# A change to a kernel

A Trainium2 kernel in raw Bass. Each change is traced through the code before it is run; then its result is given, and at the end why.

## The inputs

From the reference program:

~~~python
kernel_name = 'mk_vit_tower_d2_tok_img1024_r4_a0db8c'
~~~

The reference program's inputs, by name, type and shape:

~~~text
x: float32 [16, 3, 96, 96]
L0_tok_W_lin: float32 [256, 768]
L0_tok_b_lin: float32 [256]
L0_tok_class_token: float32 [1, 1, 256]
L0_tok_position_embeddings: float32 [1, 37, 256]
L0_attn_norm1_w: float32 [256]
L0_attn_norm2_w: float32 [256]
L0_attn_g_wq: float32 [256, 256]
L0_attn_g_kv_down: float32 [256, 64]
L0_attn_g_k_up: float32 [64, 64]
L0_attn_g_v_up: float32 [64, 64]
L0_attn_g_wo: float32 [256, 256]
L0_attn_l_wq: float32 [256, 256]
L0_attn_l_wk: float32 [256, 64]
L0_attn_l_wv: float32 [256, 64]
L0_attn_l_wo: float32 [256, 256]
L0_ffn_gate_w: float32 [32, 256]
L0_ffn_gate_bias: float32 [32]
L0_ffn_expert_gate: float32 [32, 128, 256]
L0_ffn_expert_up: float32 [32, 128, 256]
L0_ffn_expert_down: float32 [32, 256, 128]
L0_ffn_shared_gate: float32 [256, 256]
L0_ffn_shared_up: float32 [256, 256]
L0_ffn_shared_down: float32 [256, 256]
L1_attn_qkv_w: float32 [768, 256]
L1_attn_qkv_b: float32 [768]
L1_attn_out_w: float32 [256, 256]
L1_attn_out_b: float32 [256]
L1_ffn_w1: float32 [1024, 256]
L1_ffn_b1: float32 [1024]
L1_ffn_w2: float32 [256, 1024]
L1_ffn_b2: float32 [256]
~~~

## The kernel

This version passes the check below. Parts that the changes do not touch are left out, as marked.

~~~python
from contextlib import ExitStack
import concourse.bass as bass
from concourse import mybir
B = 16
PATCH, GRID = 16, 6
S = GRID * GRID + 1
T = B * S
D = 256
P = 128
C = D // P
KT = 3 * PATCH * PATCH // P
HEADS, KVH, HD = 16, 4, 16
LAT = 64
HALF = T // 2
# ... lines 15 to 18 left out
TP = 640
# ... lines 20 to 23 left out
EXPERTS, TOPK, GROUPS, PER_GROUP = 32, 8, 4, 8
SHARED = 2
UNITS = EXPERTS + SHARED
INNER = 128
EW = 3 * D
# ... lines 29 to 35 stand in the diff
BUSY = ((7, (0, 4, 14)), (0, (5, 0, 10)), (3, (5, 0, 8)), (7, (6, 4, 14)), (3, (5, 4, 10)))
LEAD = 3
ATTENTION_BUSY = 5
QK_UNITS = ((0, 0), (1, 0), (2, 0), (2, 1), (0, 1), (1, 1))
# ... lines 40 to 45 left out
PROJ_BANKS = (4, 6, 2)
MEAN_BANKS = (0, 1, 3, 0, 1, 0)
QP, MIN_RANGE = 127.0, 1e-6
ROUND = 1.5 * 2.0 ** 23
# ... lines 50 to 56 left out
NCONST = _columns(CONST_COLS, [
    ("ident", P), ("mean", P), ("headmean", P), ("swap", P), ("ones", P), ("pairs", P), ("pair_ones", VP), ("minus_ident", S),
    ("cos_g", S), ("sin_g", S), ("cos_l", S), ("sin_l", S), ("onehot4", 4),
    ("tie", 16)])
NVEC = _columns(VEC_COLS, [
    ("pos", C * S), ("base", C * S), ("norm1", C), ("norm2", C), ("qkv_b", 6), ("out_b", C),
    ("b1", FC), ("b2", C), ("gate_bias", EXPERTS)])
NBF = P + S
def program(nc, x, w_lin, consts, consts_bf, vecs, g_wq, g_down, g_k, g_v, g_wo, l_wq, l_wk, l_wv, l_wo,
            gate_w, experts, qkv_w, out_w, w1, w2, weights, out):
    f32, f32r, bf16 = mybir.dt.float32, mybir.dt.float32r, mybir.dt.bfloat16
    ALU, ACT, AX = mybir.AluOpType, mybir.ActivationFunctionType, mybir.AxisListType
    with ExitStack() as ctx:
        def sb(name, shape, dt=f32):
            return ctx.enter_context(nc.sbuf_tensor(name, shape, dt))
        def sem(name):
            return ctx.enter_context(nc.semaphore(name))
# ... lines 74 to 76 left out
        hid = region[:, 0:FC * T].rearrange("p (c t) -> p c t", c=FC)
# ... lines 78 to 93 left out
        w2_sb = sb("w2_sb", [P, FC * D])
        w1q = sb("w1q", [P, C, FF], bf16)
        w2q = sb("w2q", [P, FC, D], bf16)
# ... lines 97 to 101 left out
        xn = sb("xn", [P, C, TP])
# ... lines 103 to 157 left out
                 [z[:].rearrange("p c t -> p (c t)") for z in (x0, sq)])]
        sg, gu, act = ra, rb, rt
        ah = sb("ah", [P, 2, HALF], f32r)
        al = sb("al", [P, 2, HALF], f32r)
# ... lines 162 to 169 stand in the diff
        b1s = sb("b1s", [P, FC])
        b2s = sb("b2s", [P, C])
        eps = sb("eps", [P, 4])
        spare = sb("spare", [P, 16])
        rc = sb("rc", [P, G4 * S])
        psum = ctx.enter_context(nc.psum_tensor("psum", [P, 8, 512], f32))
        ps = [psum[:, i, :] for i in range(8)]
        def const(name, rows=P):
            a, b = CONST_COLS[name]
            return cst[0:rows, a:b]
# ... lines 180 to 184 left out
        def half(hf):
            return slice(hf * HALF, (hf + 1) * HALF)
# ... lines 187 to 238 left out
        s_log = sem("router_logits_summed")
# ... lines 240 to 262 left out
        s_qvar = sem("last_query_variants_ready")
        s_obias = sem("value_bias_projected")
        s_sq_s = sem("row_scores_summed")
# ... lines 266 to 284 stand in the diff
        s_out = sem("result_stored")
        s_dve = sem("vector_step")
        s_act_own = sem("scalar_step")
# ... lines 288 to 299 left out
        def _(sp):
# ... lines 301 to 329 left out
            def spread_weights(i, row):
                sp.dma_start(wb[:, i, :], row.broadcast_to([P, T])).then_inc(s_wb[i], 16)
# ... lines 332 to 359 left out
        def _(pool):
# ... lines 361 to 363 left out
            nc.gpsimd.memset(xn[:, :, T:TP], 0.0).then_inc(s_init, 1)
# ... lines 365 to 367 left out
            def norm_weighted(n, weight, factor):
                src = x0 if n == 1 else xc
                for hf in range(2):
# ... lines 371 to 374 left out
                    for c in range(C):
                        ins = nc.gpsimd.tensor_scalar(xn[:, c, half(hf)], src[:, c, half(hf)],
                                                      weight[:, c:c + 1], -0.5 * factor, ALU.mult, ALU.mult)
                    ins.then_inc(s_xw, 1)
            def rope_sums(a):
                for u in range(NPROJ):
# ... lines 381 to 384 left out
                    nc.gpsimd.tensor_tensor(rt[:, u % 2, :], ra[:, u % 2, :], rb[:, u % 2, :], ALU.add)\
# ... lines 386 to 391 left out
            def link(ins):
                own[0] += 1
                ins.then_inc(s_pool_own, 1)
                pool.wait_ge(s_pool_own, own[0])
            def layer_norm_stream(hf):
                pool.wait_ge(s_ars, 2 + hf + 1)
                y, v, t = ars0[:, half(hf)], var[:, half(hf)], nt[:, half(hf)]
                link(nc.gpsimd.tensor_tensor(t, v, y, ALU.mult))
                link(nc.gpsimd.tensor_tensor(t, t, y, ALU.mult))
                link(nc.gpsimd.tensor_scalar(t, t, -0.5, 1.5, ALU.mult, ALU.add))
                link(nc.gpsimd.tensor_tensor(t, t, y, ALU.mult))
                nc.gpsimd.tensor_tensor(x0[:, :, half(hf)], xc[:, :, half(hf)],
                                        t.unsqueeze(1).broadcast_to([P, C, HALF]), ALU.mult).then_inc(s_x0s, 1)
# ... lines 405 to 412 left out
            for hf in range(2):
                for c in range(C):
                    ins = nc.gpsimd.tensor_tensor(h[:, c, half(hf)], h[:, c, half(hf)], x0[:, c, half(hf)], ALU.add)
# ... lines 416 to 428 left out
            def quantise_piece(k):
                w, wq_ = ((w1_sb, w1q), (w2_sb, w2q))[k // WPIECES]
                cols = slice(k % WPIECES * WPIECE, (k % WPIECES + 1) * WPIECE)
                nc.gpsimd.tensor_scalar(w[:, cols], w[:, cols], inv[:, k // WPIECES:k // WPIECES + 1], ROUND,
                                        ALU.mult, ALU.add).then_inc(s_wqt, 1)
                pool.wait_ge(s_wqt, k + 1)
                nc.gpsimd.tensor_scalar(wq_[:].rearrange("p c n -> p (c n)")[:, cols], w[:, cols], 1.0, -ROUND,
                                        ALU.mult, ALU.add).then_inc(s_wq, 1)
# ... lines 437 to 439 left out
            for u in range(NRING, UNITS):
                low_part(u, u % NRING)
                k = u - NRING
                if k == 0:
                    pool.wait_ge(s_sc, 1)
# ... lines 445 to 449 left out
            for p in range(PAIRS):
                pool.wait_ge(s_mx, p + 1)
                if p >= 2:
                    pool.wait_ge(s_s, 2 * PAIRS + p - 1)
# ... lines 454 to 466 stand in the diff
            def link(ins):
                own[0] += 1
                ins.then_inc(s_act_own, 1)
                act_e.wait_ge(s_act_own, own[0])
# ... lines 471 to 474 left out
            for k in range(KT):
# ... lines 476 to 479 left out
                nc.scalar.activation(pw_hi[i], w_lin_sb[:, k, :], ACT.Copy).then_inc(s_pwh, 1)
                for hf in range(2):
                    nc.scalar.activation(px_hi[i][:, half(hf)], patches[:, k, half(hf)], ACT.Copy).then_inc(s_pxh, 1)
# ... lines 483 to 489 left out
            def norm(n, mean=True, eps_at=0):
# ... lines 491 to 500 left out
                for hf in range(2):
                    act_e.wait_ge(s_var, 2 * n + hf + 1)
                    link(nc.scalar.activation(ars[:, half(hf)], ps[2 + hf][:, 0:HALF], ACT.Abs_reciprocal_sqrt,
                                              bias=eps[:, eps_at:eps_at + 1]))
                    nc.scalar.activation(nt[:, half(hf)], ars[:, half(hf)], ACT.Square).then_inc(s_ars, 1)
            def layer_norm_scale(hf):
                act_e.wait_ge(s_xn, hf + 1)
                nc.scalar.activation(var[:, half(hf)], ps[2 + hf][:, 0:HALF], ACT.Identity, bias=eps[:, 0:1])
                nc.scalar.activation(ars0[:, half(hf)], ps[2 + hf][:, 0:HALF], ACT.Abs_reciprocal_sqrt,
                                     bias=eps[:, 0:1]).then_inc(s_ars, 1)
            def latent_copied(hf):
                act_e.wait_ge(s_lat, hf + 1)
                nc.scalar.activation(latent[:, half(hf)], ps[2 + hf][0:LAT, 0:HALF], ACT.Copy).then_inc(s_latv, 1)
            def key_variants(a, hf):
                act_e.wait_ge(s_qk, a * NPROJ + QK_UNITS.index((2, hf)) + 1)
                if a == 1:
                    act_e.wait_ge(s_s, PAIRS)
                for g in range(ACT_VARIANTS):
                    ins = nc.scalar.activation(km[:, 0, g, half(hf)], sq[:, 0, half(hf)], ACT.Copy,
                                               scale=const("onehot4")[:, g:g + 1])
                ins.then_inc(s_km, 1)
            def qk_units(a):
                for u in range(NPROJ + 1):
# ... lines 524 to 528 left out
                    if u < NPROJ:
# ... lines 530 to 532 left out
                        nc.scalar.activation(qcopy[:, u % 2, :], ps[PROJ_BANKS[u % 3]][:, 0:HALF], ACT.Copy)\
# ... lines 534 to 536 left out
                    if u >= 1:
# ... lines 538 to 541 left out
                        nc.scalar.activation(rs[:, (u - 1) % 2, :], ps[MEAN_BANKS[u - 1]][:, 0:HALF],
                                             ACT.Abs_reciprocal_sqrt, bias=eps[:, 2:3]).then_inc(s_qars, 1)
# ... lines 544 to 548 left out
            def last_query_variants(hf):
                for c in range(C):
                    for g in range(4):
                        ins = nc.scalar.activation(qvar[hf][c][:, g, :], qt[:, c, half(hf)], ACT.Copy,
                                                   scale=const("onehot4")[:, g:g + 1])
# ... lines 554 to 562 left out
            def exponentials(a, p):
# ... lines 564 to 568 left out
                nc.scalar.activation(e[0:ROWS, p % 2, 0:EC].rearrange("p (k n) -> p k n", k=2),
                                     psum[0:ROWS, sb0:sb0 + 2, 0:HALFPOS * S], ACT.Exp,
                                     scale=HD ** -0.5 * (0.25 if a < 2 else 1.0)).then_inc(s_e, 1)
# ... lines 572 to 585 left out
            def high_part(u, i, r, reused=True):
# ... lines 587 to 590 left out
                nc.scalar.activation(wh[i], ring[i], ACT.Copy).then_inc(s_wsh, 1)
# ... lines 592 to 597 left out
            for hf in range(2):
                act_e.wait_ge(s_xn, 4 + hf + 1)
                nc.scalar.activation(xh[:, :, half(hf)], xn[:, :, half(hf)], ACT.Copy, scale=-0.5).then_inc(s_xh, 1)
            act_e.wait_ge(s_log, 1)
            nc.scalar.activation(sig[:].rearrange("p t n -> p (t n)"), ps[6][:, 0:TT * EXPERTS], ACT.Sigmoid, scale=-0.5)\
                .then_inc(s_sig, 1)
            load_table(ACT.Silu)
            def expert_unit(n, j, gate, bank=4):
                act_e.wait_ge(s_g, n + 1)
                nc.scalar.activation(gate, ps[bank][:, 0:HALF], ACT.Silu).then_inc(s_sg, 1)
                act_e.wait_ge(s_act, n + 1)
                nc.scalar.activation(ah[:, j, :], act[:, j, :], ACT.Copy).then_inc(s_ah, 1)
# ... lines 610 to 616 left out
            def silu(n, gate, bank):
                act_e.wait_ge(s_g, n + 1)
                nc.scalar.activation(gate, ps[bank][:, 0:HALF], ACT.Silu).then_inc(s_sg, 1)
            def rounded(n):
                act_e.wait_ge(s_act, n + 1)
                nc.scalar.activation(ah[:, n % 2, :], act[:, n % 2, :], ACT.Copy).then_inc(s_ah, 1)
# ... lines 623 to 645 left out
            for hf in range(2):
                nc.scalar.activation(h[:, 0, half(hf)], ps[hf][:, 0:HALF], ACT.Copy).then_inc(s_h, 1)
            norm(3)
            load_table(ACT.Exp)
            for hf in range(2):
                for c in range(C):
                    act_e.wait_ge(s_qkps, 4 * hf + c + 1)
                    nc.scalar.activation(qt[:, c, half(hf)], ps[4 + 2 * c + hf][:, 0:HALF], ACT.Identity,
                                         bias=vector("qkv_b")[:, c:c + 1], scale=-0.5).then_inc(s_qkev, 1)
# ... lines 655 to 657 left out
            for b in range(4):
# ... lines 659 to 661 left out
                for j in range(2):
                    rows = slice(64 * j, 64 * j + S)
                    ins = nc.scalar.activation(v16[rows, 4 * b:4 * b + 4, :, j, :],
                                               ps[VALUE_BANKS[b]][rows, :].rearrange("p (i h d) -> p i h d", i=4, h=HEADS // 2),
                                               ACT.Copy, scale=-0.5)
                ins.then_inc(s_v, 1)
            for p in range(1, PAIRS):
# ... lines 669 to 680 stand in the diff
                    .then_inc(s_hs, 1)
            for hf in range(2):
                act_e.wait_ge(s_fin, 2 * hf + 2)
                act_e.dma_start(out[:, 1, half(hf)], x0[:, 1, half(hf)]).then_inc(s_out, 16)
        @block.vector
        def _(dve):
            own = [0]
            def link(ins):
                own[0] += 1
                ins.then_inc(s_dve, 1)
                dve.wait_ge(s_dve, own[0])
            def bc(ap, dims):
                return ap.broadcast_to(dims)
# ... lines 694 to 699 left out
            def norm_apply(n, count, eps_at=0):
                for hf in range(2):
                    dve.wait_ge(s_ars, count + hf + 1)
                    t, y = nt[:, half(hf)], ars[:, half(hf)]
                    link(nc.vector.scalar_tensor_tensor(t, ps[2 + hf][:, 0:HALF], eps[:, eps_at:eps_at + 1], t,
                                                        ALU.add, ALU.mult))
                    link(nc.vector.scalar_tensor_tensor(t, t, -3.0, y, ALU.add, ALU.mult))
                    if n < 2:
                        dve.wait_ge(s_xw, 2 * n + hf + 1)
                    nc.vector.tensor_tensor(xn[:, :, half(hf)], (xn if n < 2 else xc)[:, :, half(hf)],
# ... lines 710 to 722 stand in the diff
                names = (("cos_g", "sin_g"), ("cos_l", "sin_l"))[a]
                cos, sin = (bc(const(x).unsqueeze(1), [P, HB, S]) for x in names)
                def images(ap):
                    return ap.rearrange("p (b s) -> p b s", s=S)
                for u in range(NPROJ + 1):
# ... lines 728 to 737 left out
                    if u >= 1:
# ... lines 739 to 741 left out
                        link(nc.vector.scalar_tensor_tensor(t, t, eps[:, 2:3], rs2[:, k, :], ALU.add, ALU.mult))
# ... lines 743 to 745 left out
                        ins = nc.vector.scalar_tensor_tensor(dst, t, -3.0, rt[:, k, :], ALU.add, ALU.mult)
                        ins.then_inc(s_qk, 1)
                    if u >= 2 and QK_UNITS[u - 2][0] == 2:
                        hf = QK_UNITS[u - 2][1]
                        for g in range(ACT_VARIANTS, 4):
                            ins = nc.vector.tensor_scalar(km[:, 0, g, half(hf)], sq[:, 0, half(hf)],
                                                          const("onehot4")[:, g:g + 1], None, ALU.mult)
                        ins.then_inc(s_kmv, 1)
            def normalise_grouped(a, p):
                n = a * PAIRS + p
                dve.wait_ge(s_o, n + 1)
                bank = ps[p % 2]
                if n >= 1:
                    dve.wait_ge(s_on, n)
                link(nc.vector.reciprocal(rc[:], bank[:, G4 * S:2 * G4 * S]))
                nc.vector.tensor_tensor(ot4[:, :, 2 * p * S:2 * (p + 1) * S].rearrange("p c (b s) -> p b c s", b=2),
                                        bank[:, 0:G4 * S].rearrange("p (b c s) -> p b c s", b=2, c=C),
                                        rc[:].rearrange("p (b c s) -> p b c s", b=2, c=C), ALU.mult).then_inc(s_on, 1)
            def normalise_outputs(p):
                n = 2 * PAIRS + p
                dve.wait_ge(s_o, n + 1)
                bank = ps[p % 2]
                dve.wait_ge(s_on, n)
                link(nc.vector.reciprocal(rc[:], bank[:, G4 * S:2 * G4 * S]))
                nc.vector.tensor_tensor(ot[:, :, 2 * p * S:2 * (p + 1) * S].rearrange("p c (b s) -> p b c s", b=2),
                                        bank[:, 0:G4 * S].rearrange("p (b c s) -> p b c s", b=2, c=C),
# ... lines 772 to 783 left out
            link(nc.vector.tensor_tensor(posb[:].rearrange("p c s -> p (c s)"), vector("pos"), vector("base"),
                                         ALU.add))
            for hf in range(2):
                dve.wait_ge(s_tok, hf + 1)
                for c in range(C):
                    ins = nc.vector.tensor_tensor(
                        h[:, c, half(hf)].rearrange("p (b s) -> p b s", s=S),
                        ps[2 * c + hf][:, 0:HALF].rearrange("p (b s) -> p b s", s=S),
                        bc(posb[:, c, :].unsqueeze(1), [P, HB, S]), ALU.add)
# ... lines 793 to 795 left out
            for a in range(2):
# ... lines 797 to 804 left out
                for hf in range(2):
# ... lines 806 to 810 left out
                    for m in range(C):
                        y = (x0, h)[a][:, m, half(hf)]
                        ins = nc.vector.tensor_tensor(y, y, ps[4 + 2 * m + hf][:, 0:HALF], ALU.add)
                    ins.then_inc((s_x0, s_h)[a], 1)
# ... lines 815 to 827 stand in the diff
                nc.vector.tensor_tensor(act[:, j, :], sg[:, j, :], ps[5 + 2 * j][:, 0:HALF], ALU.mult).then_inc(s_act, 1)
            dve.wait_ge(s_sig, 1)
            bias = bc(vector("gate_bias").unsqueeze(1), [P, TT, EXPERTS])
            link(nc.vector.tensor_tensor(choice[:], sig[:], bias, ALU.add))
# ... lines 832 to 834 left out
            link(ins)
            link(nc.vector.tensor_tensor(gsum[:], top[:, :, :, 0], top[:, :, :, 1], ALU.add))
# ... lines 837 to 839 left out
            link(nc.vector.tensor_tensor(geq[:], others, mine, ALU.is_equal))
            flat = lambda ap: ap.rearrange("p t a b -> p t (a b)")
            link(nc.vector.tensor_tensor(flat(geq[:]), flat(geq[:]),
                                         bc(const("tie").unsqueeze(1), [P, TT, 16]), ALU.mult))
            link(nc.vector.tensor_tensor(flat(gcmp[:]), flat(gcmp[:]), flat(geq[:]), ALU.add))
            link(nc.vector.tensor_reduce(grank[:], gcmp[:], AX.X, ALU.add))
            link(nc.vector.tensor_scalar(grank[:], grank[:], 2.0, None, ALU.is_lt))
            link(nc.vector.tensor_tensor(
# ... lines 848 to 851 left out
            link(nc.vector.tensor_scalar(masked[:], masked[:], 0.0, None, ALU.add))
            for t in range(TT):
                ins = nc.vector.max(top[:, t, 0, :], masked[:, t, :])
            link(ins)
            for t in range(TT):
                ins = nc.vector.match_replace(repl[:, t, :], top[:, t, 0, :], masked[:, t, :], -3.0e38)
            link(ins)
            shared_product(1, 1)
            link(nc.vector.tensor_tensor(repl[:], repl[:], masked[:], ALU.not_equal))
            link(nc.vector.tensor_tensor(wts[:], repl[:], sig[:], ALU.mult))
            link(nc.vector.tensor_reduce(wsum[:], wts[:], AX.X, ALU.add))
            link(nc.vector.tensor_scalar(wsum[:], wsum[:], 1e-20, None, ALU.add))
            link(nc.vector.reciprocal(wsum[:], wsum[:]))
            link(nc.vector.tensor_scalar(wsum[:], wsum[:], ROUTED_SCALING, None, ALU.mult))
# ... lines 866 to 925 left out
            for hf in range(2):
                for c in range(C):
                    dve.wait_ge(s_qkps, 4 * hf + 2 + c + 1)
                    nc.vector.tensor_scalar(kt[:, c, half(hf)], ps[2 * c + hf][:, 0:HALF], -0.5,
                                            vector("qkv_b")[:, 2 + c:3 + c], ALU.mult, ALU.add).then_inc(s_kev, 1)
                dve.wait_ge(s_kev, 2 * hf + 2)
                for c in range(C):
                    for g in range(4):
                        ins = nc.vector.tensor_scalar(kvar[:, c, g, half(hf)], kt[:, c, half(hf)],
                                                      const("onehot4")[:, g:g + 1], None, ALU.mult)
                ins.then_inc(s_kvar, 1)
            nc.vector.tensor_copy(pairs_r, const("pairs")).then_inc(s_kmr, 1)
            dve.wait_ge(s_obias, 1)
            nc.vector.tensor_tensor(outb[:], ps[3][:, 0:C], vector("out_b"), ALU.add).then_inc(s_obias, 1)
            for p in range(PAIRS + 2):
                if p < PAIRS:
# ... lines 942 to 944 left out
                    nc.vector.tensor_reduce(
                        mx[:, p % 2, :].rearrange("p (k h) -> p k h", k=2),
                        psum[:, 4:6, 0:HALFPOS * S].rearrange("p k (h s) -> p k h s", s=S), AX.X, ALU.max)\
# ... lines 948 to 951 left out
            for hf in range(2):
                dve.wait_ge(s_wo, 4 + hf + 1)
                for m in range(C):
                    ins = nc.vector.scalar_tensor_tensor(h[:, m, half(hf)], ps[4 + 2 * m + hf][:, 0:HALF],
                                                         outb[:, m:m + 1], h[:, m, half(hf)],
                                                         ALU.add, ALU.add)
                ins.then_inc(s_h, 1)
            centre(4)
            norm_apply(4, 10)
# ... lines 961 to 992 stand in the diff
                ins = nc.vector.tensor_scalar(x0[:, m, :], h[:, m, :], b2s[:, m:m + 1], None, ALU.add)
            link(ins)
            for hf in range(2):
                dve.wait_ge(s_f2, hf + 1)
                for m in range(C):
                    ins = nc.vector.scalar_tensor_tensor(x0[:, m, half(hf)], ps[2 * m + hf][:, 0:HALF], sxw[:, 1:2],
                                                         x0[:, m, half(hf)], ALU.mult, ALU.add)
                    ins.then_inc(s_fin, 1)
        @block.tensor
        def _(pe):
            def mm(out_, lhsT, rhs, start, stop):
                return nc.tensor.matmul(out_, lhsT, rhs, start=start, stop=stop, skip_group_check=True)
            def keep_busy(bank, count, lhsT=ident_bf, rhs=cstb[:, 0:1].broadcast_to([P, HALF])):
                for _ in range(count):
                    mm(ps[bank][:, 0:HALF], lhsT, rhs, True, True)
            def norm(n, mean=True):
                spare_bank, busy = BUSY[n]
                if n:
                    keep_busy(spare_bank, busy[0])
                if mean:
                    for hf in range(2):
                        pe.wait_ge(s_h, cent_count(n, hf))
                        if n == 3:
                            pe.wait_ge(s_hd, hf + 1)
                        for c in range(C):
# ... lines 1018 to 1024 stand in the diff
                    pe.wait_ge(s_sq, 2 * n + hf + 1)
                    for c in range(C):
                        ins = mm(ps[2 + hf][:, 0:HALF], const("mean"), sq[:, c, half(hf)], c == 0, c == C - 1)
                    ins.then_inc(s_var, 1)
                keep_busy(spare_bank, busy[2])
            def latent_sums(hf):
                pe.wait_ge(s_xn, hf + 1)
                pe.wait_ge(s_ars, 2 + hf + 1)
                for c in range(C):
                    ins = mm(ps[2 + hf][0:LAT, 0:HALF], down_sb[:, c, :], xn[:, c, half(hf)], c == 0, c == C - 1)
                ins.then_inc(s_lat, 1)
            def projection(a, u):
# ... lines 1037 to 1043 left out
                bank = ps[PROJ_BANKS[u % 3]][:, 0:HALF]
                if j == 2 and a == 0:
                    ins = mm(bank, gk_sb[:], latent[:, half(hf)], True, True)
                else:
                    for c in range(C):
                        w = wq_sb[a][:, c, j * P:(j + 1) * P] if j < 2 else lk_sb[:, c, :]
                        ins = mm(bank, w, xn[:, c, half(hf)], c == 0, c == C - 1)
                ins.then_inc(s_proj, 1)
            def exchange(a, u):
# ... lines 1053 to 1056 left out
                mm(ps[5 + 2 * (u % 2)][:, 0:HALF], const("swap"), qcopy[:, u % 2, :], True, True)\
                    .then_inc(s_swap, 1)
            def head_mean_squares(a, u):
# ... lines 1060 to 1063 left out
                mm(ps[MEAN_BANKS[u]][:, 0:HALF], const("headmean"), sq2[:, u % 2, :], True, True).then_inc(s_qms, 1)
# ... lines 1065 to 1076 left out
            def row_scores(p):
# ... lines 1078 to 1080 left out
                for b in range(2):
                    at = (2 * p + b) * S
                    for c in range(C):
                        cols = slice((2 * b + c) * 2 * S, (2 * b + c + 1) * 2 * S)
                        for r in range(2):
                            rows = slice(64 * r, 64 * r + 64)
                            for g in range(2):
                                ins = mm(ps[4 + r][64 * g:64 * g + 64, cols].rearrange("p (v s) -> p v s", v=2),
                                         qt[rows, c, at:at + 64], kvar[rows, c, g:4:2, at:at + S], True, True)
                ins.then_inc(s_sq_s, 1)
            def scores(a, p):
                n = a * PAIRS + p
                b0 = score_bank(a, p)
                if a < 2:
                    if p >= 2:
                        pe.wait_ge(s_e, n - 1)
                    for gp in range(2):
                        rows = slice(64 * gp, 64 * gp + 64)
                        for b in range(2):
                            mm(ps[b0 + gp][64 * b:64 * b + 64, 0:HALFPOS * S].rearrange("p (h s) -> p h s", s=S),
                               ident_bf[rows, rows], causal_bf[rows, :].unsqueeze(1).broadcast_to([64, HALFPOS, S]),
                               True, False)
                else:
# ... lines 1104 to 1107 left out
                    for gp in range(2):
                        mm(ps[b0 + gp][0:ROWS, 0:HALFPOS * S], pairs_r[:, 0:ROWS],
# ... lines 1110 to 1148 left out
            def weighted_values(p):
# ... lines 1150 to 1153 left out
                for b in range(2):
                    for c in range(C):
                        for j in range(4):
                            mm(ps[p % 2][VP * j:VP * (j + 1), (2 * b + c) * S:(2 * b + c + 1) * S],
                               v16[0:ROWS, 2 * p + b, 4 * c + j, :, :].rearrange("p g d -> p (g d)"),
                               ex[:, j // 2, b, c, j % 2, :], True, True)
                for j in range(4):
                    ins = mm(ps[p % 2][VP * j:VP * (j + 1), G4 * S:2 * G4 * S].rearrange("p (b c n) -> p b c n", b=2, c=C),
                             const("pair_ones", ROWS), ex[:, j // 2, :, :, j % 2, :], True, True)
                ins.then_inc(s_o, 1)
            def project_grouped(a):
                for hf in range(2):
                    pe.wait_ge(s_on, a * PAIRS + PAIRS // 2 * (hf + 1))
                    for m in range(C):
                        for c in range(C):
                            ins = mm(ps[4 + 2 * m + hf][:, 0:HALF], wo_sb[:, c, m * P:(m + 1) * P],
                                     ot4[:, c, half(hf)], c == 0, c == C - 1)
                    ins.then_inc(s_wo, 1)
            def project_out():
                for hf in range(2):
                    pe.wait_ge(s_on, 2 * PAIRS + PAIRS // 2 * (hf + 1))
                    for m in range(C):
                        for c in range(C):
                            ins = mm(ps[4 + 2 * m + hf][:, 0:HALF], outw_sb[:, c, m * P:(m + 1) * P],
                                     ot[:, c, half(hf)], c == 0, c == C - 1)
                    ins.then_inc(s_wo, 1)
            def value_sums(a, j):
                for i in range(HB):
                    at = (HB * j + i) * S
                    for c in range(a + 1):
                        for g in range(2):
                            out_ = ps[3 - j][64 * g:64 * g + 64, i * KVH * HD:(i + 1) * KVH * HD]
                            if a == 0:
                                ins = mm(out_, latent[:, at:at + 64], gv_sb[:], True, True)
                            else:
                                ins = mm(out_, xn[:, c, at:at + 64], lv_sb[:, c, :], c == 0, c == C - 1)
# ... lines 1190 to 1194 left out
            def attention(a):
                for p in range(PAIRS + 1):
# ... lines 1197 to 1202 left out
                    if p >= 1:
                        if p == 1:
                            if a == 0:
                                keep_busy(2, ATTENTION_BUSY)
# ... lines 1207 to 1212 left out
            def last_value_sums(b):
                pe.wait_ge(s_kev, b + 1)
                for i in range(4):
                    at = (4 * b + i) * S
                    for k in range(C):
                        for j in range(2):
                            wv = qkv_sb[:, k, 2 * D:3 * D].rearrange("p (h g d) -> p h g d", g=2, d=HD)[:, :, j, :]
                            ins = mm(ps[VALUE_BANKS[b]][64 * j:64 * j + 64, i * P:(i + 1) * P]
                                     .rearrange("p (h d) -> p h d", d=HD),
                                     xn[:, k, at:at + 64], wv, k == 0, k == C - 1)
                ins.then_inc(s_vps, 1)
            def last_attention():
# ... lines 1225 to 1227 left out
                for m in range(C):
                    for k in range(C):
                        ins = mm(ps[3][:, m:m + 1], outw_sb[:, k, m * P:(m + 1) * P], vector("qkv_b")[:, 4 + k:5 + k],
# ... lines 1231 to 1241 left out
                for p in range(PAIRS):
                    if p + 2 < PAIRS:
                        row_scores(p + 2)
                    if p + 1 < PAIRS:
                        scores(2, p + 1)
# ... lines 1247 to 1260 stand in the diff
                i = k % PATCH_SLOTS
                pe.wait_ge(s_pwh, k + 1)
                for hf in range(2):
                    pe.wait_ge(s_pxh, 2 * k + hf + 1)
                    for c in range(C):
                        mm(ps[2 * c + hf][:, 0:HALF], pw_hi[i][:, c * P:(c + 1) * P], px_hi[i][:, half(hf)], k == 0, False)
                pe.wait_ge(s_pwl, k + 1)
                for hf in range(2):
                    for c in range(C):
                        mm(ps[2 * c + hf][:, 0:HALF], pw_lo[i][:, c * P:(c + 1) * P], px_hi[i][:, half(hf)], False, False)
                    pe.wait_ge(s_pxl, 2 * k + hf + 1)
                    for c in range(C):
                        ins = mm(ps[2 * c + hf][:, 0:HALF], pw_hi[i][:, c * P:(c + 1) * P], px_lo[i][:, half(hf)],
# ... lines 1274 to 1282 left out
            for a in range(2):
# ... lines 1284 to 1287 left out
                pe.wait_ge(s_rope, NPROJ * (a + 1) - 1)
                half_ready(a, 0)
                attention(a)
# ... lines 1291 to 1297 stand in the diff
            pe.wait_ge(s_cent, cent_count(2, 1))
            seed(0)
            pe.wait_ge(s_moe_w, 48)
            pe.wait_ge(s_xn, 5)
            for t in range(TT):
                if t == HALF // P:
                    pe.wait_ge(s_xn, 6)
                for c in range(C):
                    ins = mm(ps[6][:, t * EXPERTS:(t + 1) * EXPERTS], xn[:, c, t * P:(t + 1) * P],
                             gate_sb[:, c, :], c == 0, c == C - 1)
            ins.then_inc(s_log, 1)
            def three(out_, parts_w, parts_x, start, stop):
                (w_hi, w_lo), (x_hi, x_lo) = parts_w, parts_x
                mm(out_, w_hi, x_hi, start, False)
                mm(out_, w_hi, x_lo, False, False)
                return mm(out_, w_lo, x_hi, False, stop)
            def gate_sums(u, i, hf, bank):
                for c in range(C):
                    cols = slice(c * INNER, (c + 1) * INNER)
                    ins = three(ps[bank][:, 0:HALF], (wh[i][:, cols], wl[i][:, cols]),
                                (xh[:, c, half(hf)], xl[:, c, half(hf)]), c == 0, c == C - 1)
                ins.then_inc(s_g, 1)
            def linear_sums(u, i, hf, bank):
                for c in range(C):
                    cols = slice(D + c * INNER, D + (c + 1) * INNER)
                    ins = three(ps[bank][:, 0:HALF], (wh[i][:, cols], wl[i][:, cols]),
                                (xh[:, c, half(hf)], xl[:, c, half(hf)]), c == 0, c == C - 1)
                ins.then_inc(s_u, 1)
            def up_sums(u, i, hf, bank=4, waits=None):
# ... lines 1327 to 1331 left out
                gate_sums(u, i, hf, bank)
                if waits != 0:
                    pe.wait_ge(s_act, n)
                linear_sums(u, i, hf, bank + 1)
            def down_sums(u, i, hf, shared=False):
                n = 2 * u + hf
                pe.wait_ge(s_ah, n + 1)
                for m in range(C):
                    cols = slice(2 * D + m * P, 2 * D + (m + 1) * P)
                    for w in (wh, wl):
                        mm(ps[2 * m + hf][:, 0:HALF], w[i][:, cols], ah[:, hf, :], False, False)
# ... lines 1343 to 1346 left out
                for m in range(C):
                    cols = slice(2 * D + m * P, 2 * D + (m + 1) * P)
                    ins = mm(ps[2 * m + hf][:, 0:HALF], wh[i][:, cols], al[:, hf, :], False, False)
# ... lines 1350 to 1355 left out
            pe.wait_ge(s_sc, 1)
# ... lines 1357 to 1392 left out
            mm(ps[7][0:1, 0:1], const("ones")[:, 0:1], const("ones")[:, 0:1], True, True).then_inc(s_acc, 1)
            norm(3)
            for hf in range(2):
                pe.wait_ge(s_xn, 6 + hf + 1)
                for part in range(2):
                    for c in range(C):
                        bank = ps[4 * (1 - part) + 2 * c + hf][:, 0:HALF]
                        for k in range(C):
                            ins = mm(bank, qkv_sb[:, k, part * D + c * P:part * D + (c + 1) * P],
                                     xn[:, k, half(hf)], k == 0, k == C - 1)
                        ins.then_inc(s_qkps, 1)
# ... lines 1404 to 1433 stand in the diff
                                 hidq[:, ch, half(hf)], n == 0, n == FC - 1)
                    if n == FC - 1:
                        ins.then_inc(s_f2, 1)
def constants():
# ... lines 1438 to 1444 left out
    put("ident", np.eye(P))
# ... lines 1446 to 1448 left out
    put("ones", 1.0)
# ... lines 1450 to 1467 left out
def layouts(i):
# ... lines 1469 to 1517 left out
    a["w2"] = chunks(i["L1_ffn_w2"].T).reshape(P, FC * D)
# ... lines 1519 to 1536 left out
~~~

## The check

Each version is built for the chip and then run in the instruction-level simulator with its race detector on. The run must end, and the outputs must be finite and agree with the reference within bounds. A version can fail by a data race, a semaphore race, a deadlock, NaN or inf, wrong values, a read of memory that it has not written, or a refusal by the build. The simulator fills memory that was never written with NaN and refuses most reads of bytes that still belong to an earlier tile.

## Change 1, to the kernel above

~~~diff
--- before.py
+++ after.py
@@ -29,7 +29,9 @@
 TT = 5
 FF = 1024
 FC = FF // P
-DVE_CHUNKS, ACT_CHUNKS, POOL_CHUNKS = (4, 5), 4, (6, 7)
+DVE_CHUNKS, ACT_CHUNKS = (6, 7), 6
+HIDDEN_STEPS = ((6, 0), (6, 1), (0, 1), (7, 0), (1, 1), (7, 1), (2, 1), (3, 1), (4, 1), (5, 1))
+HIDDEN_ORDER = tuple(ch for ch, step in HIDDEN_STEPS if step)
 ROUTED_SCALING = 2.5
 LN_EPS, RMS_EPS = 1e-5, 1e-6
 START_BUSY = 19
@@ -162,8 +164,8 @@
         hidq = km[:].rearrange("p c i t -> p (c i t)").bitcast(bf16)[:, 0:FC * T].rearrange("p (c t) -> p c t", c=FC)
         xq = sq[:].rearrange("p c t -> p (c t)").bitcast(bf16)[:, 0:C * T].rearrange("p (c t) -> p c t", c=C)
         peak = sb("peak", [P, FC])
-        pk = sb("pk", [P, 4])
-        pk1 = sb("pk1", [1, 4])
+        pk = sb("pk", [P, 6])
+        pk1 = sb("pk1", [P, 4])
         scale = sb("scale", [P, 4])
         inv = sb("inv", [P, 4])
         sxw = sb("sxw", [P, 2])
@@ -266,19 +268,16 @@
         s_mx = sem("row_maxima_read")
         s_dg = sem("maxima_on_diagonals")
         s_pk = sem("peaks_ready")
-        s_pkt = sem("peaks_in_a_row")
-        s_pk1 = sem("peak_reduced")
-        s_pkb = sem("peak_broadcast")
+        s_pkb = sem("peaks_on_all_partitions")
         s_sc = sem("scales_ready")
         s_wqt = sem("ffn_weight_scaled")
         s_wq = sem("ffn_weights_quantised")
+        s_xs2 = sem("ffn_input_scaled")
         s_xq = sem("ffn_input_quantised")
         s_f1 = sem("ffn_first_summed")
         s_hid = sem("hidden_ready")
         s_hpk = sem("hidden_peak_read")
         s_hs = sem("hidden_scaled")
-        s_hqp = sem("hidden_quantised_by_pool")
-        s_hqs = sem("hidden_scaled_by_pool")
         s_hq = sem("hidden_quantised")
         s_f2 = sem("ffn_second_summed")
         s_fin = sem("result_ready")
@@ -454,13 +453,6 @@
                 nc.gpsimd.tensor_tensor(dg[:, p % 2, :, :], mx[:, p % 2, :].unsqueeze(2).broadcast_to([P, HEADS, S]),
                                         const("minus_ident").unsqueeze(1).broadcast_to([P, HEADS, S]), ALU.mult)\
                     .then_inc(s_dg, 1)
-            pool.wait_ge(s_sc, 5)
-            for i, ch in enumerate(POOL_CHUNKS):
-                nc.gpsimd.tensor_scalar(hid[:, ch, :], hid[:, ch, :], inv[:, 3:4], ROUND, ALU.mult, ALU.add)\
-                    .then_inc(s_hqs, 1)
-                pool.wait_ge(s_hqs, i + 1)
-                nc.gpsimd.tensor_scalar(hidq[:, ch, :], hid[:, ch, :], 1.0, -ROUND, ALU.mult, ALU.add)\
-                    .then_inc(s_hqp, 1)
         @block.scalar
         def _(act_e):
             own = [0]
@@ -669,12 +661,19 @@
                 exponentials(2, p)
             norm(4)
             load_table(ACT.Gelu)
+            act_e.wait_ge(s_sc, 2)
+            nc.scalar.activation(xn[:, :, half(1)], xn[:, :, half(1)], ACT.Copy, bias=ROUND, scale=inv[:, 2:3])\
+                .then_inc(s_xs2, 1)
             act_e.wait_ge(s_sc, 4)
-            for ch in range(FC):
+            for ch in range(FC - 1):
                 act_e.wait_ge(s_f1, ch + 1)
                 bank = 4 + 2 * (ch % 2)
                 nc.scalar.activation(hid[:, ch, :].rearrange("p (h t) -> p h t", h=2), psum[:, bank:bank + 2, 0:HALF],
                                      ACT.Gelu, bias=b1s[:, ch:ch + 1], scale=sxw[:, 0:1]).then_inc(s_hid, 1)
+            act_e.wait_ge(s_f1, FC)
+            for hf in range(2):
+                nc.scalar.activation(hid[:, FC - 1, half(hf)], ps[4 + 2 * ((FC - 1) % 2) + hf][:, 0:HALF],
+                                     ACT.Gelu, bias=b1s[:, FC - 1:FC], scale=sxw[:, 0:1]).then_inc(s_hid, 1)
             act_e.wait_ge(s_sc, 5)
             for ch in range(ACT_CHUNKS):
                 nc.scalar.activation(hid[:, ch, :], hid[:, ch, :], ACT.Copy, bias=ROUND, scale=inv[:, 3:4])\
@@ -710,13 +709,12 @@
                                             bc(t.unsqueeze(1), [P, C, HALF]), ALU.mult).then_inc(s_xn, 1)
             def weight_peak(k, w):
                 nc.vector.tensor_reduce(pk[:, k:k + 1], w[:], AX.X, ALU.max, apply_absolute_value=True).then_inc(s_pk, 1)
-            def reduce_peaks(k, n, bank, count):
-                dve.wait_ge(s_pkt, count)
-                nc.vector.tensor_reduce(pk1[0:1, k:k + n], ps[bank][0:1, 0:n * P].rearrange("p (n c) -> p n c", n=n),
-                                        AX.X, ALU.max).then_inc(s_pk1, 1)
-            def scales_of(k, n, bank, count, factor=1.0):
+            def scales_of(k, n, bank, count, factor=1.0, parts=1):
                 dve.wait_ge(s_pkb, count)
-                link(nc.vector.tensor_scalar(scale[:, k:k + n], ps[bank][:, 0:n], MIN_RANGE * factor, 1.0 / QP,
+                link(nc.vector.tensor_reduce(pk1[:, k:k + n],
+                                             ps[bank][:, 0:n * parts * P].rearrange("p (n c) -> p n c", n=n),
+                                             AX.X, ALU.max))
+                link(nc.vector.tensor_scalar(scale[:, k:k + n], pk1[:, k:k + n], MIN_RANGE * factor, 1.0 / QP,
                                              ALU.max, ALU.mult))
                 return nc.vector.reciprocal(inv[:, k:k + n], scale[:, k:k + n])
             def qk_units(a):
@@ -815,13 +813,12 @@
                 if a == 0:
                     weight_peak(1, w2_sb)
             centre(2)
-            reduce_peaks(0, 2, 6, 1)
             norm_apply(2, 6)
             for hf in range(2):
                 dve.wait_ge(s_xh, hf + 1)
                 nc.vector.scalar_tensor_tensor(xl[:, :, half(hf)], xn[:, :, half(hf)], -0.5,
                                                xh[:, :, half(hf)].bitcast(f32), ALU.mult, ALU.subtract).then_inc(s_xs, 1)
-            scales_of(0, 2, 7, 1).then_inc(s_sc, 1)
+            scales_of(0, 2, 6, 1).then_inc(s_sc, 1)
             def shared_product(n, j):
                 dve.wait_ge(s_sg, n + 1)
                 dve.wait_ge(s_u, n + 1)
@@ -961,32 +958,36 @@
             dve.wait_ge(s_xn, 10)
             nc.vector.tensor_reduce(pk[:, 2:3], xn[:, :, 0:T], AX.XY, ALU.max, apply_absolute_value=True)\
                 .then_inc(s_pk, 1)
-            reduce_peaks(2, 1, 7, 2)
             scales_of(2, 1, 7, 2, 2.0).then_inc(s_sc, 1)
             dve.wait_ge(s_sc, 2)
-            link(nc.vector.tensor_scalar(xn[:, :, 0:T], xn[:, :, 0:T], inv[:, 2:3], ROUND, ALU.mult, ALU.add))
-            nc.vector.tensor_scalar(xq[:], xn[:, :, 0:T], -ROUND, None, ALU.add).then_inc(s_xq, 1)
+            link(nc.vector.tensor_scalar(xn[:, :, half(0)], xn[:, :, half(0)], inv[:, 2:3], ROUND, ALU.mult, ALU.add))
+            nc.vector.tensor_scalar(xq[:, :, half(0)], xn[:, :, half(0)], -ROUND, None, ALU.add).then_inc(s_xq, 1)
             nc.vector.scalar_tensor_tensor(sxw[:, 0:1], scale[:, 0:1], -0.5, scale[:, 2:3], ALU.mult, ALU.mult)\
                 .then_inc(s_sc, 1)
+            dve.wait_ge(s_xs2, 1)
+            nc.vector.tensor_scalar(xq[:, :, half(1)], xn[:, :, half(1)], -ROUND, None, ALU.add).then_inc(s_xq, 1)
             dve.wait_ge(s_sc, 3)
             nc.vector.tensor_scalar(b1s[:], vector("b1"), sxw[:, 0:1], -1.0, ALU.mult, ALU.mult).then_inc(s_sc, 1)
-            for ch in range(FC):
+            for ch in range(FC - 1):
                 dve.wait_ge(s_hid, ch + 1)
-                ins = nc.vector.tensor_reduce(peak[:, ch:ch + 1], hid[:, ch, :], AX.X, ALU.max,
-                                              apply_absolute_value=True)
-            link(ins)
-            nc.vector.tensor_reduce(pk[:, 3:4], peak[:], AX.X, ALU.max).then_inc(s_pk, 1)
-            reduce_peaks(3, 1, 3, 3)
-            scales_of(3, 1, 3, 3).then_inc(s_sc, 1)
+                nc.vector.tensor_reduce(peak[:, ch:ch + 1], hid[:, ch, :], AX.X, ALU.max, apply_absolute_value=True)
+            dve.wait_ge(s_hid, FC)
+            link(nc.vector.tensor_reduce(peak[:, FC - 1:FC], hid[:, FC - 1, half(0)], AX.X, ALU.max,
+                                         apply_absolute_value=True))
+            nc.vector.tensor_reduce(pk[:, 4:5], peak[:], AX.X, ALU.max).then_inc(s_pk, 1)
+            dve.wait_ge(s_hid, FC + 1)
+            nc.vector.tensor_reduce(pk[:, 5:6], hid[:, FC - 1, half(1)], AX.X, ALU.max, apply_absolute_value=True)\
+                .then_inc(s_pk, 1)
+            scales_of(3, 1, 3, 3, 1.0, 2).then_inc(s_sc, 1)
             nc.vector.tensor_tensor(sxw[:, 1:2], scale[:, 1:2], scale[:, 3:4], ALU.mult).then_inc(s_sc, 1)
             dve.wait_ge(s_sc, 5)
-            for ch in DVE_CHUNKS:
-                ins = nc.vector.tensor_scalar(hid[:, ch, :], hid[:, ch, :], inv[:, 3:4], ROUND, ALU.mult, ALU.add)
-            link(ins)
-            for ch in (*DVE_CHUNKS, *range(ACT_CHUNKS)):
-                if ch < ACT_CHUNKS:
-                    dve.wait_ge(s_hs, ch + 1)
-                nc.vector.tensor_scalar(hidq[:, ch, :], hid[:, ch, :], -ROUND, None, ALU.add).then_inc(s_hq, 1)
+            for ch, step in HIDDEN_STEPS:
+                if step == 0:
+                    link(nc.vector.tensor_scalar(hid[:, ch, :], hid[:, ch, :], inv[:, 3:4], ROUND, ALU.mult, ALU.add))
+                else:
+                    if ch < ACT_CHUNKS:
+                        dve.wait_ge(s_hs, ch + 1)
+                    nc.vector.tensor_scalar(hidq[:, ch, :], hid[:, ch, :], -ROUND, None, ALU.add).then_inc(s_hq, 1)
             dve.wait_ge(s_sc, 6)
             link(nc.vector.tensor_scalar(b2s[:], vector("b2"), sxw[:, 1:2], None, ALU.mult))
             for m in range(C):
@@ -1018,7 +1019,7 @@
                             ins = mm(ps[hf][:, 0:HALF], const("mean"), h[:, c, half(hf)], c == 0, c == C - 1)
                         ins.then_inc(s_mean, 1)
                     if n == 2:
-                        peak_rows(0, 2, 6, 2)
+                        peaks_spread(0, 2, 6, 2)
                     spare_bank = 7
                     keep_busy(spare_bank, busy[1])
                 for hf in range(2):
@@ -1247,14 +1248,12 @@
                     if p == 0:
                         pe.wait_ge(s_v, 8)
                     weighted_values(p)
-            def peak_rows(k, n, bank, count):
+            def peaks_spread(k, n, bank, count):
                 pe.wait_ge(s_pk, count)
                 for q in range(n):
-                    ins = mm(ps[bank][0:1, q * P:(q + 1) * P], pk[:, k + q:k + q + 1], const("ident"), True, True)
-                ins.then_inc(s_pkt, 1)
-            def peak_broadcast(k, n, bank, count):
-                pe.wait_ge(s_pk1, count)
-                mm(ps[bank][:, 0:n], const("ones", 1), pk1[0:1, k:k + n], True, True).then_inc(s_pkb, 1)
+                    ins = mm(ps[bank][:, q * P:(q + 1) * P], pk[:, k + q:k + q + 1].broadcast_to([P, P]), const("ident"),
+                             True, True)
+                ins.then_inc(s_pkb, 1)
             pe.wait_ge(s_zero, 1)
             keep_busy(7, START_BUSY, zeros[:, 0:P], zeros[:, 0:HALF])
             for k in range(KT):
@@ -1291,7 +1290,6 @@
                 pe.wait_ge(s_wo_w, 16 * (a + 1))
                 project_grouped(a)
             norm(2)
-            peak_broadcast(0, 2, 7, 1)
             def seed(m):
                 for hf in range(2):
                     mm(ps[2 * m + hf][:, 0:HALF], const("ident"), h[:, m, half(hf)], True, False)
@@ -1404,30 +1402,25 @@
             last_attention()
             project_out()
             norm(4)
-            keep_busy(7, 8)
-            peak_rows(2, 1, 7, 3)
-            peak_broadcast(2, 1, 7, 2)
-            keep_busy(0, 10)
+            keep_busy(7, 30)
+            peaks_spread(2, 1, 7, 3)
+            keep_busy(0, 12)
             pe.wait_ge(s_wq, 2 * WPIECES)
-            pe.wait_ge(s_xq, 1)
             for ch in range(FC):
                 if ch >= 2:
                     pe.wait_ge(s_hid, ch - 1)
                 for hf in range(2):
+                    if ch == 0:
+                        pe.wait_ge(s_xq, hf + 1)
                     for c in range(C):
                         ins = mm(ps[4 + 2 * (ch % 2) + hf][:, 0:HALF], w1q[:, c, ch * P:(ch + 1) * P],
                                  xq[:, c, half(hf)], c == 0, c == C - 1)
                 ins.then_inc(s_f1, 1)
-            keep_busy(0, 10)
-            peak_rows(3, 1, 3, 4)
-            peak_broadcast(3, 1, 3, 3)
-            keep_busy(0, 10)
-            order = (*DVE_CHUNKS, *range(ACT_CHUNKS), *POOL_CHUNKS)
-            for n, ch in enumerate(order):
-                if ch in POOL_CHUNKS:
-                    pe.wait_ge(s_hqp, POOL_CHUNKS.index(ch) + 1)
-                else:
-                    pe.wait_ge(s_hq, n + 1)
+            keep_busy(0, 14)
+            peaks_spread(4, 2, 3, 5)
+            keep_busy(0, 18)
+            for n, ch in enumerate(HIDDEN_ORDER):
+                pe.wait_ge(s_hq, n + 1)
                 for hf in range(2):
                     for m in range(C):
                         ins = mm(ps[2 * m + hf][:, 0:HALF], w2q[:, ch, m * P:(m + 1) * P],
~~~

### Trace

1. The hunks in order.
- Constants: `POOL_CHUNKS` is removed. `DVE_CHUNKS` is (6, 7) and `ACT_CHUNKS` is 6. `HIDDEN_STEPS` and `HIDDEN_ORDER` are new.
- Buffers: `pk` has 6 columns, `pk1` is [P, 4].
- Semaphores: `s_pkt`, `s_pk1`, `s_hqp`, `s_hqs` go; `s_xs2` comes.
- Pool: the hidden quantisation is removed.
- Scalar: it scales `xn` half 1, the last hidden chunk is split by half, and it scales six chunks.
- Vector helpers: `reduce_peaks` is removed; `scales_of` now reduces PSUM into `pk1`.
- Vector norm 2: `reduce_peaks(0, 2, 6, 1)` before `norm_apply(2, 6)` is gone, and `scales_of` reads bank 6 instead of 7.
- Vector tail: input, peaks and hidden steps are reordered.
- PE: `peaks_spread` replaces rows plus broadcast, in banks 6, 7 and 3; the second FFN sum follows `HIDDEN_ORDER`.

2. Hidden steps. `HIDDEN_ORDER` filters step 1: 6, 0, 7, 1, 2, 3, 4, 5. That is eight chunks, each once. Vector increments `s_hq` in the same order, so PE's `pe.wait_ge(s_hq, n + 1)` matches at n=0 (chunk 6), n=3 (chunk 1) and n=7 (chunk 5). Chunks 6 and 7 each have step 0 earlier, with `link`. Chunks 0 to 5 wait `s_hs, ch + 1`, which Scalar raises over `range(ACT_CHUNKS)` = 0..5. Writers of `hid` stay disjoint, and the removed Pool block takes its only waiter, `s_hqp`, along with it.

3. Peak counts. The weight peaks bring `s_pk` to 2, `pk[:, 2:3]` to 3, `pk[:, 4:5]` to 4 and `pk[:, 5:6]` to 5. PE waits 2, 3 and 5. `s_pkb` rises to 1, 2 and 3, matching the counts given to `scales_of`. `s_sc` rises: 1 (weights), 2 (input), 3 (sxw), 4 (b1s), 5 (hidden scale), 6 (sxw 1). Every waiter value is still reached.

4. Is the new matmul legal, and does it compute the peaks? `pk[...].broadcast_to([P, P])` is stationary, with a zero step in the free dimension and partitions from dim 0. The output at (m, n) is the sum over k of pk[k]·ident[k, n] = pk[n], on all 128 rows. With n=2 it fills 256 fp32 columns, inside one 2 KiB bank. The reduction then views [P, 2, 128], or [P, 1, 256] with `parts=2`. The PSUM input is single, and the output is SBUF. The arithmetic is sound.

5. Input quantisation. Scalar waits `s_sc` 2, raised after the `xn` reduction and `inv[:, 2:3]`. It rewrites `xn` half 1 only; Vector rewrites half 0. Vector then waits `s_xs2` 1 before reading half 1. `s_xq` reaches 1 then 2, and PE at `ch == 0` waits `hf + 1` before each half. Order holds.

6. Last hidden chunk. Scalar increments `s_hid` for chunks 0..6 (7), then for halves 0 and 1 (8, 9). Vector waits 8 before half 0 and 9 before half 1. Columns 0..6 of `peak` are earlier on the same in-order queue as the linked column 7, and that link stands before the reduction of `peak`. PE's highest wait is `s_hid` 6 at ch=7. The values fit.

7. Banks in the FFN. `keep_busy(7, 30)` and `peaks_spread(2, 1, 7, 3)` write bank 7. Vector reads it before `s_sc` 2, hence before `s_xq`, while PE's chunk 1 writes bank 7 only after both `s_xq` waits. Bank 3 is read by `scales_of(3, 1, 3, 3, 1.0, 2)` before any `s_hq`, and PE's second sum writes ps[3] (m=1, hf=1) after `s_hq` 1. `keep_busy(0, 18)` stays in bank 0. Both hand-overs are ordered.

8. The same question for bank 6 in norm 2. PE writes it in `peaks_spread(0, 2, 6, 2)`, columns 0:256. What writes bank 6 next? After `norm(2)` PE runs `pe.wait_ge(s_cent, cent_count(2, 1))`, `seed(0)` (banks 0 and 1), `pe.wait_ge(s_moe_w, 48)`, `pe.wait_ge(s_xn, 5)`, then the router logits into `ps[6][:, t * EXPERTS:(t + 1) * EXPERTS]`, columns 0:160. HALF is 296, so t=0 and t=1 need only `s_xn` 5, and t=2 waits `s_xn` 6.

9. Where does Vector read bank 6? The old text had `reduce_peaks(0, 2, 6, 1)` before `norm_apply(2, 6)`. The increments of `s_xn` to 5 and 6 come from that `norm_apply`, later on Vector's in-order queue, so the wait on `s_xn` covered the read. The later `scales_of(0, 2, 7, 1)` read bank 7. The new text removes the early read, and the only consumer is `scales_of(0, 2, 6, 1)`, after `norm_apply(2, 6)` and after both `dve.wait_ge(s_xh, hf + 1)`. Vector therefore reads bank 6 after `s_xn` is 6, the very event that releases PE's logits from t=2 on.

10. Does anything else hold PE back until that read? Its waits between are `s_cent`, `s_moe_w` and `s_xn`; none is raised by or after `scales_of`. `pe.wait_ge(s_sc, 1)` comes after the logits. On Vector's side, `dve.wait_ge(s_pkb, 1)` covers only the peak write, and `s_xh` comes from Scalar, which waits `s_xn` rather than `s_log`. No wait orders either access before the other. The PE text from `norm(2)` to the logits is fully printed.

11. Consequences. Released at `s_xn` 5, PE writes logits over peak columns while Vector still has norm half 1, the `s_xh` waits and two subtractions ahead. The reduction would then take maxima over logits in columns 0:160, giving wrong weight scales. If the two overlap in time, the Trainium skill's PSUM page names it a collision of two engines in one bank and quadrant. Scalar's sigmoid also reads bank 6, with nothing between it and Vector's read.

12. Weighing. The unordered pair of PE's logits write and Vector's `scales_of` read, both in bank 6, exists on every schedule. It comes well before the FFN, and the detector sees it before any output is compared. Wrong scales would follow but rank second. The other hunks close by their waits. The forecast is a data race on PSUM bank 6.

Verdict before the run: it fails with a data race (chance of passing: 4 in 100).

### Result

The version failed with a data race.

~~~text
PsumBankConflict: PSUM bank conflict (core 0): DVE READ(psum) and the earlier PE WRITE(psum) both use PSUM bank 6, partitions 0-31, and nothing orders them: the earlier instruction is PE instruction #850 and engine DVE is only synchronized with PE instructions through #830.
Prior Instruction I-2862 :  PE Matmult out=[dt.float32@psum_set+3200:[[4096, 128], [1, 32]]] in=[dt.float32@gate_sb_set+32:[[64, 128], [1, 32]], dt.float32@xn_set+1152:[[1280, 128], [1, 128]]] start_tensor_calc=False stop_tensor_calc=True tile_size=(128, 128) tile_position=(0, 0)  update:S[router_logits_summed]++1
Current Instruction I-1373 : DVE TensorReduce wait:S[peaks_on_all_partitions]>=1 out=[dt.float32@pk1_set:[[4, 128], [1, 2]]] in=[dt.float32@psum_set+3072:[[4096, 128], [128, 2], [1, 128]]] op=AluOpType.max axis=AxisListType.X  update:S[vector_step]++1
~~~

## Trying a fix

Steps 8 to 10 found this fault: PE instruction #850 is a router-logits matmul into bank 6, and the DVE TensorReduce is `scales_of(0, 2, 6, 1)`. A repair must order that read before the logits; PE waiting for `s_sc` 1 supplies it.

~~~diff
--- before.py
+++ after.py
@@ -1298,4 +1298,5 @@
             pe.wait_ge(s_moe_w, 48)
             pe.wait_ge(s_xn, 5)
+            pe.wait_ge(s_sc, 1)
             for t in range(TT):
                 if t == HALF // P:
~~~

`s_sc` 1 comes from the reciprocal behind the linked bank 6 reduction, so the logits now follow that read, and Scalar's sigmoid follows through `s_log`. The new risk is a cycle: Vector first needs `s_xh`, which Scalar raises before its wait on `s_log`, so none appears. PE already waited for `s_sc` 1 later. A fault in the rewritten FFN tail, hidden by this early stop, is the larger remaining risk. Chance of passing: 87 in 100.

The patched version passed the check.

The pass confirms that PE's wait for `s_sc` 1 orders the bank 6 read before the logits, and that no deadlock follows; the patched version was not run on a chip. The patch cures the fault. It gives up the early start of t=0 and t=1 at `s_xn` 5, as `s_sc` 1 also implies `s_xn` 6. Calling `scales_of(0, 2, 6, 1)` before `norm_apply(2, 6)` is another place to mend, which was not run. The forecast's "must" is too strict: peaks held in a bank that nothing rewrites before the read would need no such order either. The forecast's denial of a cycle passed over left-out Scalar lines 592 to 597.

## Why change 1 failed

Two engines that use one PSUM bank and quadrant need an order between them; the Trainium skill's PSUM page gives the rule. The passing kernel read bank 6 in `reduce_peaks(0, 2, 6, 1)`, before `norm_apply`. Its increment of `s_pk1` was awaited by `peak_broadcast(0, 2, 7, 1)`, ahead of the logits. The late read used bank 7. The change leaves only a late read, in bank 6, and no wait of PE ahead of the logits is raised by or after it.

A chip would be harmed too: nothing keeps the logits off columns 0:160 before the maxima are taken, so weight scales can be wrong. The Trainium skill's PSUM page also makes overlapping accesses `PSUM_COLLISION` with corrupted reads. The chip was not run.

The trace in hindsight. Steps 8 to 10 decided it, and the recount agrees with them on the bank, the columns and the moved read. Step 2 is false in its order: `(1, 1)` stands before `(7, 1)` in `HIDDEN_STEPS`, so `HIDDEN_ORDER` is 6, 0, 1, 7, 2, 3, 4, 5 and n=3 is chunk 7. Its conclusion stands, because Vector and PE both take their order from that tuple. Step 10 leaves out PE's `s_sq` wait inside `norm(2)`, which also comes before `norm_apply(2, 6)` and so does not protect the late read. Step 9 credits only the `s_xn` route; the removed wait on `s_pk1` in `peak_broadcast` protected the read as well and more directly. Step 3 takes the first weight peak's increment from a left-out line. Step 11 also named Scalar's sigmoid reading bank 6 unordered with Vector's read; in the patched version the sigmoid follows that read through `s_sc` and `s_log`. The pass clears the FFN hand-overs of steps 5 to 7 in the simulator only.

To carry over. When a change merges two PSUM hand-overs into one and moves the remaining read later on its queue, find the next access of that bank by another engine and check that some wait ahead of it is raised by or after the moved read. A wait deleted with the old helper may have been the one that gave this order.
